# A change to a kernel

A Trainium2 kernel in raw Bass. Each change is traced through the code before it is run; then its result is given, and at the end why.

## The inputs

From the reference program:

~~~python
kernel_name = 'mk_recurrent_d2_jaxref_r4_d6d27f'
~~~

The reference program's inputs, by name, type and shape:

~~~text
L0_attn_x: float32 [4, 1024, 256]
L0_attn_proj_mat: float32 [16, 128]
L0_attn_wq: float32 [256, 256]
L0_attn_bq: float32 [256]
L0_attn_wk: float32 [256, 256]
L0_attn_bk: float32 [256]
L0_attn_wv: float32 [256, 256]
L0_attn_bv: float32 [256]
L0_attn_wo: float32 [256, 256]
L0_attn_bo: float32 [256]
L0_attn_ln1_g: float32 [256]
L0_attn_ln1_b: float32 [256]
L0_attn_w1: float32 [256, 1024]
L0_attn_b1: float32 [1024]
L0_attn_w2: float32 [1024, 256]
L0_attn_b2: float32 [256]
L0_attn_ln2_g: float32 [256]
L0_attn_ln2_b: float32 [256]
L0_ffn_W_r: float32 [256, 256]
L0_ffn_W_k: float32 [256, 256]
L0_ffn_W_v: float32 [256, 256]
L0_ffn_mu_r: float32 [256]
L0_ffn_mu_k: float32 [256]
L1_attn_W_in: float32 [1024, 256]
L1_attn_conv_w: float32 [512, 4]
L1_attn_conv_b: float32 [512]
L1_attn_W_xproj: float32 [48, 512]
L1_attn_W_dt: float32 [512, 16]
L1_attn_b_dt: float32 [512]
L1_attn_A_log: float32 [512, 16]
L1_attn_D_skip: float32 [512]
L1_attn_W_out: float32 [256, 512]
L1_ffn_gate_W: float32 [256, 8]
L1_ffn_gate_b: float32 [8]
L1_ffn_W1: float32 [8, 256, 512]
L1_ffn_b1: float32 [8, 512]
L1_ffn_W2: float32 [8, 512, 256]
L1_ffn_b2: float32 [8, 256]
L1_ffn_ln_gamma: float32 [256]
L1_ffn_ln_beta: float32 [256]
~~~

## The kernel

This version passes the check below. Parts that the changes do not touch are left out, as marked.

~~~python
import numpy as np
from contextlib import ExitStack
import concourse.bass as bass
from concourse import mybir
F32 = mybir.dt.float32
BF16 = mybir.dt.bfloat16
I32 = mybir.dt.int32
ALU = mybir.AluOpType
ACT = mybir.ActivationFunctionType
AX = mybir.AxisListType
B, L, D = 4, 1024, 256
P = 128
TB = L // P
NT = B * TB
KD = D // P
CH = 512
NC_ = L // CH
EPS = 1e-5
H, DH, M = 16, 16, 128
FF = 1024
MF = FF // P
ROUND = 1.5 * 2.0 ** 23
TURN = float(np.nextafter(np.float32(2 * np.pi), np.float32(0)))
RSQRT_SEED = float(0x5F3759DF)
E, HE = 8, 512
class Ring:
    def __init__(self, names, n):
        self.n = n
        self.of = {}
        self.uses = [0] * n
        for i, name in enumerate(names):
# ... lines 32 to 46 stand in the diff
    with ctx:
        def sb(name, shape, dt=F32):
            return ctx.enter_context(nc.sbuf_tensor(name, shape, dt))
        def sem(name):
            return ctx.enter_context(nc.semaphore(name))
        wq, wk, wv, wo = (sb(n, [P, KD, D]) for n in ("wq", "wk", "wv", "wo"))
        wr, wkk, wvv = (sb(n, [P, KD, D]) for n in ("wr", "wkk", "wvv"))
        w1 = sb("w1", [P, KD, FF])
        w2 = sb("w2", [P, MF, D])
        gate_w = sb("gate_w", [P, KD, E])
        proj = sb("proj", [P, 2, M])
        cols = sb("cols", [P, 8, KD])
        b1c = sb("b1c", [P, MF])
        omu = sb("omu", [P, 2, KD])
        ident = sb("ident_a", [P, P])
        halfpi = sb("halfpi", [P, 1])
        rnd = sb("rnd", [P, 1])
        brow = sb("brow", [1, 3 * D + E])
        bsp = sb("bsp", [1, 3, 3 * D + E], BF16)
        brs = sb("brs", [1, 3 * D + E])
        bias3 = sb("bias3", [3, 3 * D + E], BF16)
        ones3 = sb("ones3", [3, P], BF16)
        xin = sb("xin", [P, TB, D])
        xres = sb("xres", [P, TB, D])
        xn = sb("xn_a", [P, TB, D])
        xh = sb("xh", [P, TB, D])
        s1 = sb("s1", [P, TB, D])
        st = sb("st_a", [P, TB, 6])
        mv = sb("mv_a", [P, TB, 2])
        rs = sb("rs_a", [P, 4, TB])
        spare = sb("spare_a", [P, 1])
# ... lines 78 to 82 left out
        v = sb("v", [P, TB, D])
# ... lines 84 to 100 left out
        xin_in = sem("xin_in"); xres_in = sem("xres_in"); stored = sem("stored")
        full = [sem(f"full{i}") for i in range(3)]
        dve = sem("dve_chain")
        xn_ok = sem("xn_ok"); x2_ok = sem("x2_ok"); xh_ok = sem("xh_ok"); s1_ok = sem("s1_ok")
        tr_ok = sem("tr_ok"); qk_ok = sem("qk_ok"); v_ok = sem("v_ok")
        turns_ok = sem("turns_ok"); rr_ok = sem("rr_ok"); ra_ok = sem("ra_ok")
        feat_ok = sem("feat_ok"); feat_used = sem("feat_used")
        kv_ok = sem("kv_ok"); kvs_ok = sem("kvs_ok"); kv_turned = sem("kv_turned"); at_ok = sem("at_ok")
        h_ok = sem("h_ok"); mix_ok = sem("mix_ok"); th_ok = sem("th_ok")
        kr_ok = sem("kr_ok"); kact_ok = sem("kact_ok"); out_ok = sem("out_ok"); g_ok = sem("g_ok")
        x1_ok = sem("x1_ok"); xnT_ok = sem("xnT_ok"); lg_ok = sem("lg_ok")
        READ = {}
        for c in range(NC_):
            READ["xt", c] = (tr_ok, 6, c + 1)
            READ["x2", c] = (tr_ok, 6, c + 3)
            READ["xf", c] = (tr_ok, 6, c + 5)
            READ["w2", c] = (s1_ok, 4, c + 3)
            READ["xn", c] = (xnT_ok, 2, c + 1)
            for q in range(MF // 2):
                READ["h", c, q] = (h_ok, MF, c * MF // 2 + q + 1)
        for m in range(KD):
            READ["q", m] = (qk_ok, 4, m + 1)
            READ["k", m] = (qk_ok, 4, m + 3)
            READ["kk", m] = (kr_ok, 2, m + 1)
        for i in range(2):
            READ["v", i] = (v_ok, 2, i + 1)
            READ["wo", i] = (s1_ok, 4, i + 1)
            READ["r", i] = (th_ok, 2, i + 1)
            READ["vv", i] = (out_ok, 2, i + 1)
        for n in range(16):
            READ["kf", n] = (rr_ok, 32, n + 1)
            READ["qf", n] = (rr_ok, 32, n + 17)
# ... lines 133 to 145 stand in the diff
            def _(sp):
                def load(dst, src):
                    sp.dma_start(dst, src).then_inc(w_in, 16)
                tokens = lambda ap: ap.rearrange("(t p) d -> p t d", p=P)
                sp.dma_start(xin[:, :, :], tokens(g["x"][0])).then_inc(xin_in, 16)
                load(ident[:, :], g["ident"])
                with nc.allow_non_contiguous_dma(reason="vectors by channel, once"):
                    for i, n in enumerate(("bq", "bk", "ln1_g", "ln1_b", "ln2_g", "ln2_b", "mu_r", "mu_k")):
                        load(cols[:, i, :], g[n].rearrange("(k p) -> p k", p=P))
                    load(b1c[:, :], g["b1"].rearrange("(k p) -> p k", p=P))
                for i, n in enumerate(("bv", "bo", "b2", "gate_b")):
                    load(brow[:, i * D:i * D + g[n].shape[0]], g[n].rearrange("(a n) -> a n", a=1))
                for t, n in ((wq, "wq"), (wk, "wk"), (wv, "wv"), (wo, "wo"), (wr, "W_rT"), (wkk, "W_kT"), (wvv, "W_vT"),
                             (w1, "w1"), (w2, "w2"), (gate_w, "gate_W")):
                    load(t[:, :, :], g[n].rearrange("(k p) n -> p k n", p=P))
                sp.wait_ge(zeroed, 1)
                for r in range(4):
                    for e in range(2):
                        load(proj[32 * r + 16 * e:32 * r + 16 * e + 16, e, :], g["proj"])
                sp.wait_ge(bias_split, 6)
                for i in range(3):
                    sp.dma_start(bias3[i:i + 1, :], bsp[:, i, :]).then_inc(bias_in, 16)
                def batch(b, last):
                    sp.dma_start(xres[:, :, :], tokens(g["x"][b])).then_inc(xres_in, 16)
                    if not last:
                        sp.wait_ge(tr_ok, b * 6 + 4)
                        sp.dma_start(xin[:, :, :], tokens(g["x"][b + 1])).then_inc(xin_in, 16)
                    sp.wait_ge(x1_ok, b + 1)
                    sp.dma_start(tokens(g["mx_s"][bass.ds(b * L, L), D:2 * D]), s1[:, :, :]).then_inc(stored, 16)
                    sp.wait_ge(xh_ok, b * 2 * TB + 2 * TB)
                    sp.dma_start(tokens(g["xn1_s"][b]), xh[:, :, :]).then_inc(stored, 16)
                    sp.wait_ge(xnT_ok, b * NC_ + NC_)
                    sp.dma_start(g["xn1T_s"][b], kr[:, :, :]).then_inc(stored, 16)
# ... lines 179 to 185 stand in the diff
                nc.gpsimd.memset(halfpi[:, :], float(np.float32(np.pi / 2))).then_inc(prep, 1)
                nc.gpsimd.memset(rnd[:, :], ROUND).then_inc(prep, 1)
                nc.gpsimd.memset(ones3[:, :], 1.0).then_inc(prep, 1)
                nc.gpsimd.memset(kv[:, :, :, :, :], 0.0).then_inc(prep, 1)
                nc.gpsimd.memset(xnT[:, :, 0:1], 0.0).then_inc(prep, 1)
                with pool.Fori(0, B) as b:
# ... lines 192 to 198 stand in the diff
                    if ready:
                        ready(t)
                    v_.bn_stats(st[:, t, :], src[:, t, :]).then_inc(dve, 1)
                link(TB)
                v_.memset(spare[:, :], 0.0).then_inc(dve, 1)
                for t in range(TB):
                    v_.bn_aggr(mv[:, t, :], st[:, t, :]).then_inc(dve, 1)
                link(TB + 1)
                var, y, y2, h = (rs[:, i, :] for i in range(4))
                v_.tensor_scalar(var, mv[:, :, 1], EPS, None, ALU.add).then_inc(dve, 1)
                link(1)
                v_.tensor_scalar(h.bitcast(I32), var.bitcast(I32), 1, None, ALU.logical_shift_right).then_inc(dve, 1)
# ... lines 211 to 224 stand in the diff
                    v_.tensor_scalar(dst[:, t, :], src[:, t, :], mv[:, t, 0:1], rs[:, 1, t:t + 1],
                                     ALU.subtract, ALU.mult).then_inc(ok, 1)
            @block.vector
            def _(dv):
                v_ = nc.vector
                dv.wait_ge(w_in, 16 * (1 + 9 + 4 + 10 + 8))
                src = brow
                for i in range(3):
                    v_.tensor_copy(bsp[:, i, :], src[:, :]).then_inc(bias_split, 1)
                    dv.wait_ge(bias_split, 2 * i + 1)
                    v_.tensor_tensor(brs[:, :], src[:, :], bsp[:, i, :], ALU.subtract).then_inc(bias_split, 1)
                    dv.wait_ge(bias_split, 2 * i + 2)
                    src = brs
                v_.tensor_scalar(omu[:, :, :], cols[:, 6:8, :], -1.0, 1.0, ALU.mult, ALU.add).then_inc(prep, 1)
                v_.tensor_scalar(proj[:, :, :], proj[:, :, :], float(np.float32(1 / (8 * np.pi))), None, ALU.mult).then_inc(prep, 1)
                dv.wait_ge(prep, 7)
                def evac_attention(b, q):
                    dv.wait_ge(feat_used, b * 32 + 16 + 4 * q + 4)
                    v_.tensor_copy(aT[:, q // 2, (q % 2) * CH:(q % 2 + 1) * CH], atp[:, :]).then_inc(at_ok, 1)
                four = lambda ap, i: ap[:, 4 * i:4 * i + 4, :].rearrange("p t d -> p (t d)")
                def input_norms(b, link):
                    dv.wait_ge(xin_in, b * 16 + 16)
                    layer_norm_stats(v_, link, xin)
# ... lines 248 to 258 stand in the diff
                            v_.tensor_scalar(dst[:, k, :], xnT[:, k, 0:L], omu[:, i, k:k + 1], None, ALU.mult).then_inc(dve, 1)
                    link(2 * KD)
                    for i, dst in enumerate((xr, xk)):
# ... lines 262 to 270 stand in the diff
                            g_ = (s - 6) // 4
                            bank = sums[g_ % 2]
                            dv.wait_ge(feat_used, b * 32 + 4 * g_ + 4)
                            v_.tensor_copy(kvs[:, :], bank[:, 0:2 * M]).then_inc(kvs_ok, 1)
                            dv.wait_ge(kv_turned, b * 4 + g_ + 1)
                            for e in range(2):
                                turned = bank[:, (2 + e) * M:(3 + e) * M].rearrange("p (i c d) -> p i c d", i=2, c=2)
                                v_.tensor_scalar(kv[:, 2 * g_:2 * g_ + 2, e, :, DH * e:DH * e + DH], turned[:, :, :, DH * e:DH * e + DH],
                                                 1.0 / M, None, ALU.mult).then_inc(kv_ok, 1)
                        dv.wait_ge(turns_ok, b * 32 + s + 1)
                        if s >= 2:
                            dv.wait_ge(feat_ok, b * 64 + 2 * (s - 1))
                        v_.scalar_tensor_tensor(rr[:, s % 2, :], turns[:, :], ROUND, slot(*job)[:, :],
                                                ALU.subtract, ALU.subtract).then_inc(rr_ok, 1)
                        dv.wait_ge(rr_ok, b * 32 + s + 1)
                        v_.tensor_scalar(ra[:, s % 2, :].bitcast(I32), rr[:, s % 2, :].bitcast(I32), 0x7FFFFFFF, None, ALU.bitwise_and).then_inc(ra_ok, 1)
# ... lines 287 to 292 stand in the diff
                    dv.wait_ge(s1_ok, b * 4 + 2)
                    layer_norm_stats(v_, link, s1)
                    normalise(v_, xh, s1, xh_ok)
                    if not last:
                        dv.wait_ge(xh_ok, b * 2 * TB + TB)
                        input_norms(b + 1, link)
                        dv.wait_ge(x2_ok, b * TB + 2 * TB)
                    for c in range(NC_):
                        wait_full(dv, b, "w2", c)
                        v_.tensor_tensor(four(s1, c), slot("w2", c)[:, :], four(s1, c), ALU.add).then_inc(s1_ok, 1)
                    for i in range(2):
                        wait_full(dv, b, "vv", i)
                        dv.wait_ge(th_ok, b * 2 + i + 1)
                        v_.scalar_tensor_tensor(four(v, i), four(v, i), 1.0, slot("vv", i)[:, :], ALU.add, ALU.mult).then_inc(out_ok, 1)
                    dv.wait_ge(s1_ok, b * 4 + 4)
                    for i in range(2):
                        dv.wait_ge(g_ok, b * 2 + i + 1)
                        v_.tensor_tensor(four(s1, i), four(s1, i), four(v, i), ALU.mult).then_inc(dve, 1)
                    link(2)
                    dv.wait_ge(xres_in, b * 16 + 16)
                    v_.tensor_tensor(s1[:, :, :], s1[:, :, :], xres[:, :, :], ALU.add).then_inc(x1_ok, 1)
# ... lines 314 to 329 stand in the diff
            @block.scalar
            def _(ac):
                A = nc.scalar.activation
                def copy_transposed(b, name, c, dst, ok, **scale):
                    wait_full(ac, b, name, c)
                    for k in range(KD):
                        i = A(dst(k), slot(name, c)[:, k * CH:(k + 1) * CH], ACT.Identity, **{n: f(k) for n, f in scale.items()})
# ... lines 337 to 343 stand in the diff
                        copy_transposed(b, "x2", c, lambda k: x2T[:, k, c * CH:(c + 1) * CH], tr_ok,
                                        scale=lambda k: cols[:, 2, k:k + 1], bias=lambda k: cols[:, 3, k:k + 1])
                    for i, (name, dst) in enumerate((("q", qT), ("k", kT))):
# ... lines 347 to 352 stand in the diff
                        if s:
                            ac.wait_ge(rr_ok, b * 32 + s)
                        A(turns[:, :], slot(*job)[:, :], ACT.Identity, bias=rnd[:, :]).then_inc(turns_ok, 1)
                    whole_turns(0)
                    for s in range(32):
                        if s < 31:
                            whole_turns(s + 1)
                        ac.wait_ge(rr_ok, b * 32 + s + 1)
                        if s >= 2:
                            ac.wait_ge(feat_used, b * 32 + s - 1)
                        A(fs[:, s % 2, :], rr[:, s % 2, :], ACT.Sin, scale=-TURN).then_inc(feat_ok, 1)
                        ac.wait_ge(ra_ok, b * 32 + s + 1)
                        A(fc[:, s % 2, :], ra[:, s % 2, :], ACT.Sin, scale=-TURN, bias=halfpi[:, :]).then_inc(feat_ok, 1)
# ... lines 366 to 371 stand in the diff
                    for c in range(NC_):
                        copy_transposed(b, "xf", c, lambda k: x2T[:, k, c * CH:(c + 1) * CH], tr_ok,
                                        scale=lambda k: cols[:, 4, k:k + 1], bias=lambda k: cols[:, 5, k:k + 1])
                    for c in range(NC_):
                        for q in range(MF // 2):
                            wait_full(ac, b, "h", c, q)
                            if c and not q:
                                wait_full(ac, b, "w2", c - 1)
                            for j in range(2):
                                i = A(qkh[:, 2 * q + j, :], slot("h", c, q)[:, j * CH:(j + 1) * CH], ACT.Relu,
                                      bias=b1c[:, 2 * q + j:2 * q + j + 1])
                            i.then_inc(h_ok, 1)
# ... lines 384 to 391 stand in the diff
                pe.wait_ge(w_in, 16 * (1 + 9 + 4 + 10 + 8))
                pe.wait_ge(prep, 7)
                pe.wait_ge(bias_in, 48)
                def done(ins, *job):
                    ins.then_inc(full[ring.of[job][0]], 1)
                def transposes(b, name, c, src):
                    wait_slot(pe, b, name, c)
                    for k in range(KD):
                        for t in range(4):
                            i = nc.tensor.transpose(slot(name, c)[:, k * CH + t * P:k * CH + (t + 1) * P],
                                                    src[:, 4 * c + t, k * P:(k + 1) * P], ident[:, :])
                    done(i, name, c)
                def by_channel(b, job, w, x, m):
                    wait_slot(pe, b, *job)
                    for c in range(NC_):
                        for k in range(KD):
                            i = mm(slot(*job)[:, c * CH:(c + 1) * CH], w[:, k, m * P:(m + 1) * P], x[:, k, c * CH:(c + 1) * CH],
                                   start=(k == 0), stop=(k == KD - 1))
                    done(i, *job)
                def by_token(b, job, x, w, bias, nk=KD):
                    wait_slot(pe, b, *job)
                    for t in range(4):
                        out = slot(*job)[:, t * D:(t + 1) * D]
                        for k in range(nk):
                            i = mm(out, x(k, t), w[:, k, :], start=(k == 0), stop=(k == nk - 1 and bias is None))
# ... lines 417 to 423 stand in the diff
                    for c in range(NC_):
                        pe.wait_ge(x2_ok, b * TB + 4 * c + 4)
                        transposes(b, "x2", c, xin)
                    pe.wait_ge(tr_ok, b * 6 + 4)
                    for m in range(KD):
                        by_channel(b, ("q", m), wq, x2T, m)
                    for m in range(KD):
# ... lines 431 to 441 stand in the diff
                                t = 2 * tp + tt
                                ins = mm(slot("kf", s)[:, i * CH + tt * 2 * M:i * CH + (tt + 1) * 2 * M],
                                         kT[r:r + 32, mt, t * P:(t + 1) * P], proj[r:r + 32, :, :].rearrange("p e m -> p (e m)"),
                                         start=True, stop=True)
                        done(ins, "kf", s)
                    def query_turns(s):
                        mt, c, j, e = s // 8, s // 4 % 2, s // 2 % 2, s % 2
                        wait_slot(pe, b, "qf", s)
                        for i in range(2):
                            r = 32 * (2 * j + i)
                            ins = mm(slot("qf", s)[:, i * CH:(i + 1) * CH], proj[r:r + 32, e, :], qT[r:r + 32, mt, c * CH:(c + 1) * CH],
                                     start=True, stop=True)
                        done(ins, "qf", s)
                    def key_sums(s):
                        mt, j, tp = s // 8, s // 4 % 2, s % 4
                        pe.wait_ge(feat_ok, b * 64 + 2 * s + 2)
                        if s == 0:
                            pe.wait_ge(v_ok, b * 2 + 2)
                        g_ = s // 4
                        if tp == 0 and g_ >= 2:
                            pe.wait_ge(kv_ok, b * 8 + 2 * g_ - 2)
                        for tt in range(2):
                            for i in range(2):
                                for cs, f in enumerate((fs, fc)):
                                    pair = mt * 4 + 2 * j + i
                                    r = 32 * (2 * i + cs)
# ... lines 468 to 496 left out
                        if s % 4 == 2 and 6 <= s <= 18:
                            turn_sums((s - 6) // 4)
                        if u >= 16:
                            attend(u - 16).then_inc(feat_used, 1)
                    pe.wait_ge(at_ok, b * 4 + 4)
                    for i in range(2):
                        by_token(b, ("wo", i), lambda k, t: aT[:, k, (4 * i + t) * P:(4 * i + t + 1) * P], wo, 1)
                    pe.wait_ge(mix_ok, b * 4 + 4)
                    for i in range(2):
                        by_token(b, ("r", i), lambda k, t: xr[:, k, (4 * i + t) * P:(4 * i + t + 1) * P], wr, None)
                    for m in range(KD):
                        by_channel(b, ("kk", m), wkk, xk, m)
                    for c in range(NC_):
                        pe.wait_ge(xh_ok, b * 2 * TB + 4 * c + 4)
                        transposes(b, "xf", c, xh)
                    for c in range(NC_):
                        pe.wait_ge(tr_ok, b * 6 + 5 + c)
                        for q in range(MF // 2):
                            wait_slot(pe, b, "h", c, q)
                            for j in range(2):
                                m = 2 * q + j
                                for k in range(KD):
                                    ins = mm(slot("h", c, q)[:, j * CH:(j + 1) * CH], w1[:, k, m * P:(m + 1) * P],
                                             x2T[:, k, c * CH:(c + 1) * CH], start=(k == 0), stop=(k == KD - 1))
                            done(ins, "h", c, q)
                        pe.wait_ge(h_ok, b * MF + (c + 1) * MF // 2)
                        by_token(b, ("w2", c), lambda k, t: qkh[:, k, t * P:(t + 1) * P], w2, 2, MF)
# ... lines 524 to 529 stand in the diff
                    wait_slot(pe, b, "gate")
                    pe.wait_ge(xnT_ok, b * 2 + 2)
                    for t in range(TB):
                        out = slot("gate")[:, t * E:(t + 1) * E]
                        for k in range(KD):
                            mm(out, kr[:, k, t * P:(t + 1) * P], gate_w[:, k, :], start=(k == 0), stop=False)
# ... lines 536 to 541 stand in the diff
NBB, NCB, NH, NU = 3, 4, 3, KI + 1
FIRST = ([("x", 0, c) for c in range(NC_)] + [("x", 1, c) for c in range(NC_)]
         + [(k, m, c) for m in range(2) for k in ("conv", "z") for c in range(NC_)]
         + [(k, m, c) for k in ("x", "conv", "z") for m in range(2, KI) for c in range(NC_)]
         + [("bc", 0, c) for c in range(NC_)] + [("dt", 0, c) for c in range(NC_)])
FILL = {
    (0, 3): ("dt", 1, 0, 0), (0, 4): ("dt", 1, 1, 0),
    (0, 5): ("out", 0, 0, 0), (0, 6): ("out", 0, 0, 1), (0, 7): ("out", 0, 1, 0), (0, 8): ("out", 0, 1, 1),
    (0, 9): ("out", 0, 2, 0), (0, 10): ("out", 0, 2, 1), (0, 11): ("out", 0, 3, 0), (0, 12): ("out", 0, 3, 1),
    (0, 13): ("x", 0, 0, 0), (0, 14): ("x", 0, 1, 0), (0, 15): ("conv", 0, 0, 0),
    (1, 0): ("conv", 0, 0, 1), (1, 1): ("conv", 0, 1, 0), (1, 3): ("conv", 0, 1, 1),
    (1, 4): ("dt", 2, 0, 0), (1, 5): ("dt", 2, 1, 0), (1, 6): ("z", 0, 0, 0), (1, 7): ("z", 0, 1, 0),
    (1, 8): ("x", 1, 0, 0), (1, 9): ("x", 1, 1, 0),
    (1, 10): ("conv", 1, 0, 0), (1, 11): ("conv", 1, 0, 1), (1, 12): ("conv", 1, 1, 0), (1, 13): ("conv", 1, 1, 1),
    (1, 14): ("z", 1, 0, 0), (1, 15): ("z", 1, 1, 0),
    (2, 0): ("x", 2, 0, 0), (2, 1): ("x", 2, 1, 0),
    (2, 3): ("conv", 2, 0, 0), (2, 4): ("conv", 2, 0, 1), (2, 5): ("conv", 2, 1, 0), (2, 6): ("conv", 2, 1, 1),
    (2, 7): ("dt", 3, 0, 0), (2, 8): ("dt", 3, 1, 0), (2, 9): ("x", 3, 0, 0), (2, 10): ("x", 3, 1, 0),
    (2, 11): ("conv", 3, 0, 0), (2, 12): ("conv", 3, 0, 1), (2, 13): ("conv", 3, 1, 0), (2, 14): ("conv", 3, 1, 1),
    (2, 15): ("z", 2, 0, 0), (3, 0): ("z", 2, 1, 0),
    (3, 4): ("bc", 0, 0, 0), (3, 5): ("bc", 0, 0, 1), (3, 6): ("bc", 0, 1, 0), (3, 7): ("bc", 0, 1, 1),
    (3, 9): ("dt", 0, 0, 0), (3, 10): ("dt", 0, 1, 0), (3, 11): ("z", 3, 0, 0), (3, 12): ("z", 3, 1, 0),
}
PIECES = {"x": 1, "z": 1, "dt": 1, "conv": 2, "bc": 2, "out": 2}
TILES = (("conv", 0), ("z", 0), ("conv", 1), ("z", 1), ("conv", 2), ("conv", 3), ("z", 2), ("z", 3))
NQT = len(TILES)
def batch_of(b, kind, m):
# ... lines 569 to 571 left out
def half_jobs():
    at = {}
    for kind, m, c in FIRST:
        at[0, kind, m, c] = len(at)
    for b in range(B):
        for step in sorted(FILL):
            kind, m, c, piece = FILL[step]
            t = batch_of(b, kind, m)
            if 0 <= t < B and piece == PIECES[kind] - 1:
                at[t, kind, m, c] = len(at)
    for c in range(4):
        at[B - 1, "out", 0, c] = len(at)
    return at
# ... lines 585 to 587 left out
def phase_me(nc, g):
    AT = half_jobs()
    with ExitStack() as ctx:
# ... lines 591 to 597 left out
        def part(of, at, shape, dt=F32):
            n = int(np.prod(shape))
            v = of[:, at:at + n]
# ... lines 601 to 632 left out
        so = sb("m_so", [P, TB, D])
# ... lines 634 to 643 left out
        def table(shape, dt=F32):
            at = taken[0]
            taken[0] += int(np.prod(shape))
            assert taken[0] <= 8 * L
            return part(late, at, shape, dt)
# ... lines 649 to 657 left out
        def tile(shape):
            at = at_e[0]
            at_e[0] += int(np.prod(shape))
            assert at_e[0] <= 10 * L
            return part(late, at, shape)
        rr = tile([4, 2 * D]); out1 = tile([3, 2 * D]); mx = tile([4, 2 * D]); f = tile([6, D])
        xsT = tile([2, KD * P]); hs = tile([2, HE]); hT = tile([2, HE])
        st = sb("st_e", [P, 2, GROUP, 6]); mv = sb("mv_e", [P, 2, GROUP, 2]); rs = sb("rs_e", [P, 4, GROUP]); spare = sb("spare_e", [P, 1])
        Q = [ctx.enter_context(nc.psum_tensor(f"m_Q{i}", [P, 2, CH], F32)) for i in range(4)]
        pT1, pM1, pM2, pT2 = Q
        dA, du, _, Y = (q[:, :, :].rearrange("p a b -> p (a b)") for q in Q)
# ... lines 669 to 671 left out
        bc_st = sem("m_bc_stored"); stored = sem("m_stored")
# ... lines 673 to 686 left out
        def tile_at(b, kind, m):
            return b * NQT + TILES.index((kind, m))
# ... lines 689 to 692 left out
        with nc.Block() as block:
            @block.sync
            def _(sp):
# ... lines 696 to 729 left out
                def store_out(b):
                    sp.wait_ge(x_read, AT[b, "out", 0, 3] + 1)
                    sp.dma_start(g["mx_s"][b * L:(b + 1) * L, 0:D].rearrange("(t p) d -> p t d", p=P), so[:, :, :]).then_inc(stored, 16)
# ... lines 733 to 774 left out
            def _(pool):
# ... lines 776 to 793 left out
                def silu(b, kind, m):
# ... lines 795 to 797 left out
                    nc.gpsimd.tensor_tensor(dst, dst, sig[:, q % 2, :], ALU.mult).then_inc(silu_ok, 1)
                def rate(t):
                    pool.wait_ge(soft_ok, 2 * t + 2)
                    nc.gpsimd.tensor_tensor(dt[:, t % 2, :], dt[:, t % 2, :], soft[:, :], ALU.add).then_inc(dt_ok, 1)
                def times_c(b, i):
# ... lines 803 to 807 left out
                    nc.gpsimd.tensor_tensor(pr[:, n % NH, :], h[:, n % NH, :], cb[:, n % NCB, :], ALU.mult).then_inc(pr_ok, 1)
# ... lines 809 to 854 left out
                pool.wait_ge(stored, 16 * B)
                def index(r, n, i):
                    return bass.IndirectOffsetOnAxis(ap=ext[:, r, n, i:i + 1], axis=0)
                for n in range(NTILE):
# ... lines 859 to 861 left out
                    nc.gpsimd.indirect_dma_start(rr[:, n % 4, 0:D], None, g["xn1_s"].rearrange("b n d -> (b n) d"), index(0, n, 0)).then_inc(r_in[n % 4], 16)
# ... lines 863 to 865 left out
                for n in range(NTILE + 8):
                    if n < NTILE:
# ... lines 868 to 870 left out
                        nc.gpsimd.indirect_dma_start(rr[:, n % 4, :], None, g["r1_s"], index(1, n, 0)).then_inc(r_in[n % 4], 16)
                    if 0 <= n - 4 < NTILE:
                        if n - 4 >= 4:
                            pool.wait_ge(fin, 2 * (n - 8) + 2)
                        nc.gpsimd.indirect_dma_start(mx[:, n % 4, :], None, g["mx_s"], index(1, n - 4, 1)).then_inc(mx_in[n % 4], 16)
                    if n >= 8:
                        pool.wait_ge(fin, 2 * (n - 8) + 2)
                        nc.gpsimd.indirect_dma_start(g["og_s"], index(1, n - 8, 2), f[:, (n - 8) % 6, :], None).then_inc(og_out[(n - 8) % 6], 16)
            @block.scalar
            def _(ac):
# ... lines 881 to 886 left out
                def evacuate(b, kind, m, c):
                    at = AT[b, kind, m, c]
                    t = b * KI + m
                    ac.wait_ge(x_full, at + 1)
                    src = X[at % 2]
# ... lines 892 to 917 left out
                    else:
                        if b:
                            ac.wait_ge(stored, 16 * b)
                        A(so[:, 2 * c:2 * c + 2, :].rearrange("p t d -> p (t d)"), src[:, :], ACT.Identity).then_inc(x_read, 1)
                def sigmoid(b, kind, m, link):
# ... lines 923 to 925 left out
                    if link == 0:
# ... lines 927 to 930 left out
                    elif link == 1:
# ... lines 932 to 936 left out
                def softplus(t, link):
                    if link == 0:
# ... lines 939 to 1052 left out
                for kind, m, c in FIRST:
                    evacuate(0, kind, m, c)
                    if c and (kind, m) in TILES:
                        for link in range(3):
                            sigmoid(0, kind, m, link)
                for link in range(2):
                    softplus(0, link)
# ... lines 1060 to 1116 left out
            def _(dv):
# ... lines 1118 to 1124 left out
                v_.tensor_scalar(acol[:, :, :], acol[:, :, :], -1.0, None, ALU.mult).then_inc(a_ok, 1)
                for m in range(KI):
                    for k in range(DC):
                        v_.tensor_scalar(tapd[:, m, k, :], ident[:, :], taps[:, m, k:k + 1], None, ALU.mult).then_inc(diag_ok, 1)
                    v_.tensor_scalar(skipd[:, m, :], ident[:, :], vecs[:, 1, m:m + 1], None, ALU.mult).then_inc(diag_ok, 1)
# ... lines 1130 to 1136 left out
                def route():
                    dv.wait_ge(rt_act, 1)
                    step(v_.tensor_reduce(m8, ex, AX.X, ALU.add))
                    step(v_.reciprocal(m8, m8))
                    step(v_.tensor_tensor(ex, ex, over_e(m8, NT), ALU.mult))
# ... lines 1142 to 1153 left out
                    for r in range(2):
# ... lines 1155 to 1162 left out
                        step(v_.tensor_tensor_scan(flat(inc), flat(keep), flat(tot), 0.0, ALU.mult, ALU.add))
                        step(v_.tensor_tensor(tot, inc, tot, ALU.subtract))
                        step(v_.tensor_scalar(cnt[:, 0, :], inc[:, :, NT - 1], 1.0 / P, (P / 2 - 0.5) / P, ALU.mult, ALU.add))
                        step(v_.tensor_scalar(cnt[:, 0, :], cnt[:, 0, :], ROUND, ROUND, ALU.add, ALU.subtract))
                        step(v_.tensor_tensor_scan(cnt[:, 1, :], one8, cnt[:, 0, :], 0.0, ALU.mult, ALU.add))
                        step(v_.tensor_tensor(cnt[:, 2, :], cnt[:, 1, :], cnt[:, 0, :], ALU.subtract))
                        step(v_.tensor_scalar(cnt[:, 2, :], cnt[:, 2, :], float(P), None, ALU.mult))
                        step(v_.tensor_tensor(a8, R0[:, 0:NT * E].rearrange("p (t e) -> p t e", e=E), tot.rearrange("p e t -> p t e"), ALU.add))
                        step(v_.tensor_tensor(a8, a8, over_t(cnt[:, 2, :], NT), ALU.add))
                        step(v_.tensor_tensor(a8, a8, oh, ALU.mult))
                        step(v_.tensor_reduce(posf, a8, AX.X, ALU.add))
                        step(v_.tensor_copy(pos[:, r, :], posf))
                        step(v_.tensor_tensor(jge, jidx, over_t(cnt[:, 1, :], NTILE), ALU.is_ge))
                        step(v_.tensor_reduce(jf, jge, AX.X, ALU.add))
# ... lines 1177 to 1187 left out
                def drive(t):
# ... lines 1189 to 1192 left out
                    v_.tensor_tensor(du[:, :], dt[:, t % 2, :], u[:, t % NU, :], ALU.mult).then_inc(du_ok, 1)
                def times_b(n):
# ... lines 1195 to 1199 left out
                    v_.tensor_tensor(dB[:, n % 2, :], du[:, :], bb[:, n % NBB, :], ALU.mult).then_inc(dB_ok, 1)
                def scan(n):
# ... lines 1202 to 1205 left out
                    v_.tensor_tensor_scan(h[:, n % NH, :], dA[:, :], dB[:, n % 2, :], 0.0, ALU.mult, ALU.add).then_inc(h_ok, 1)
                def gate(t):
# ... lines 1208 to 1211 left out
                    v_.tensor_tensor(yT[:, t % KI, :], zs[:, t % NU, :], Y[:, :], ALU.mult).then_inc(yg_ok, 1)
# ... lines 1213 to 1216 left out
                for n in range(B * STEPS):
# ... lines 1218 to 1222 left out
                    if n >= NS and n % NS == 1:
                        gate(n // NS - 1)
                gate(B * KI - 1)
                def boost(n):
# ... lines 1227 to 1230 left out
                    v_.scalar_tensor_tensor(out1[:, n % 3, 0:D], pM2[:, n % 2, 0:D], 0.5, rr[:, n % 4, 0:D], ALU.mult, ALU.add).then_inc(row_ok, 1)
                    v_.scalar_tensor_tensor(out1[:, n % 3, D:], pM2[:, n % 2, 0:D], w, rr[:, n % 4, 0:D], ALU.mult, ALU.add).then_inc(row_ok, 1)
                    dv.wait_ge(row_ok, 2 * n + 2)
                    v_.memset(spare[:, 0:1], 0.0).then_inc(m2c, 1)
                c = [0]
                def link(ins):
                    ins.then_inc(ln, 1)
                    c[0] += 1
                    dv.wait_ge(ln, c[0])
                def fuse(n):
# ... lines 1241 to 1245 left out
                    v_.scalar_tensor_tensor(dst, pM2[:, (NTILE + n) % 2, 0:D], w, rr[:, n % 4, D:], ALU.mult, ALU.add).then_inc(m2c, 1)
                    dv.wait_ge(m2c, NTILE + n + 1)
                    link(v_.bn_stats(st[:, n // 3 % 2, n % 3, :], dst))
                    link(v_.bn_aggr(mv[:, n // 3 % 2, n % 3, :], st[:, n // 3 % 2, n % 3, :]))
                def normalise(q):
                    var, y, y2 = (rs[:, i, :] for i in range(3))
                    link(v_.tensor_scalar(var, mv[:, q % 2, :, 1], EPS, None, ALU.add))
                    link(v_.tensor_scalar(y2.bitcast(I32), var.bitcast(I32), 1, None, ALU.logical_shift_right))
                    link(v_.tensor_scalar(y.bitcast(I32), y2.bitcast(I32), -1.0, RSQRT_SEED, ALU.mult, ALU.add))
                    for _ in range(4):
                        link(v_.tensor_tensor(y2, y, y, ALU.mult))
                        link(v_.scalar_tensor_tensor(y2, y2, -0.5, var, ALU.mult, ALU.mult))
                        link(v_.scalar_tensor_tensor(y, y2, 1.5, y, ALU.add, ALU.mult))
                    for i in range(GROUP):
                        dst = f[:, (q * GROUP + i) % 6, :]
                        v_.scalar_tensor_tensor(dst, dst, mv[:, q % 2, i, 0:1], gamma[:, 0, :], ALU.subtract, ALU.mult).then_inc(ln, 1)
                    c[0] += GROUP
                    dv.wait_ge(ln, c[0])
                    for i in range(GROUP):
                        dst = f[:, (q * GROUP + i) % 6, :]
                        v_.scalar_tensor_tensor(dst, dst, y[:, i:i + 1], gamma[:, 1, :], ALU.mult, ALU.add).then_inc(fn, 1)
                def finish(n):
# ... lines 1268 to 1270 left out
                    v_.tensor_tensor(dst, dst, mx[:, n % 4, 0:D], ALU.mult).then_inc(fin, 1)
                    dv.wait_ge(fin, 2 * n + 1)
                    v_.tensor_tensor(dst, dst, mx[:, n % 4, D:], ALU.add).then_inc(fin, 1)
# ... lines 1274 to 1284 left out
            def _(pe):
# ... lines 1286 to 1290 left out
                def half_job(b, kind, m, c, piece=0):
                    at = AT[b, kind, m, c]
                    dst = X[at % 2]
                    if piece == 0 and at >= 2:
                        pe.wait_ge(x_read, at - 1)
# ... lines 1296 to 1318 left out
                    if piece == PIECES[kind] - 1:
                        assert at == done[0]
                        done[0] += 1
                        ins.then_inc(x_full, 1)
                def skip_term(t):
# ... lines 1324 to 1327 left out
                    for c in range(NC_):
                        mm(half(Y, c), skipd[:, t % KI, :], half(u[:, t % NU, :], c), start=True, stop=False, skip_group_check=True)
                def add_state(n):
                    pe.wait_ge(pr_ok, n + 1)
                    for c in range(NC_):
# ... lines 1333 to 1449 left out
~~~

## The check

Each version is built for the chip and then run in the instruction-level simulator with its race detector on. The run must end, and the outputs must be finite and agree with the reference within bounds. A version can fail by a data race, a semaphore race, a deadlock, NaN or inf, wrong values, a read of memory that it has not written, or a refusal by the build. The simulator fills memory that was never written with NaN and refuses most reads of bytes that still belong to an earlier tile.

## Change 1, to the kernel above

~~~diff
--- before.py
+++ after.py
@@ -32,15 +32,17 @@
             s = i % n
             self.of[name] = (s, self.uses[s])
             self.uses[s] += 1
-JOBS_A = (
+PRE = (
     [("xt", c) for c in range(NC_)] + [("x2", c) for c in range(NC_)]
     + [("q", m) for m in range(KD)] + [("k", m) for m in range(KD)] + [("v", i) for i in range(2)]
-    + [("kf", n) for n in range(16)] + [("qf", n) for n in range(16)]
+)
+BODY = (
+    [("kf", n) for n in range(16)] + [("qf", n) for n in range(16)]
     + [("wo", i) for i in range(2)] + [("r", i) for i in range(2)] + [("kk", m) for m in range(KD)] + [("xf", c) for c in range(NC_)]
     + [j for c in range(NC_) for j in [("h", c, q) for q in range(MF // 2)] + [("w2", c)]]
     + [("vv", i) for i in range(2)]
-    + [("xn", c) for c in range(NC_)] + [("gate",)]
 )
+JOBS_A = BODY + PRE + [("xn", c) for c in range(NC_)] + [("gate",)]
 def phase_a(nc, g):
     ring = Ring(JOBS_A, 3)
     ctx = ExitStack()
@@ -133,13 +135,28 @@
         READ["gate",] = (lg_ok, 1, 1)
         def slot(*job):
             return W[ring.of[job][0]]
+        first = [sum(ring.of[j][0] == s for j in PRE) for s in range(3)]
         def wait_full(e, b, *job):
             s, use = ring.of[job]
-            e.wait_ge(full[s], b * ring.uses[s] + use + 1)
+            if job in PRE:
+                if isinstance(b, int) and b == 0:
+                    e.wait_ge(full[s], sum(ring.of[j][0] == s for j in PRE[:PRE.index(job) + 1]))
+                    return
+                b = b - 1
+            elif job in (("xn", 0), ("xn", 1), ("gate",)) and isinstance(b, int):
+                use -= first[s]
+            e.wait_ge(full[s], b * ring.uses[s] + first[s] + use + 1)
         def wait_slot(e, b, *job):
-            at = JOBS_A.index(job)
-            if at >= 3:
-                s, per, k = READ[JOBS_A[at - 3]]
+            before = JOBS_A[JOBS_A.index(job) - 3] if JOBS_A.index(job) >= 3 else None
+            if job in PRE:
+                if isinstance(b, int) and b == 0:
+                    before = PRE[PRE.index(job) - 3] if PRE.index(job) >= 3 else None
+                elif before not in PRE:
+                    b = b - 1
+            elif isinstance(b, int) and before in PRE:
+                before = BODY[(JOBS_A.index(job) - 3) - len(PRE)]
+            if before:
+                s, per, k = READ[before]
                 e.wait_ge(s, b * per + k)
         with nc.Block() as block:
             @block.sync
@@ -179,7 +196,7 @@
                 with sp.Fori(0, B - 1) as b:
                     batch(b, False)
                 batch(B - 1, True)
-                sp.wait_ge(stored, 48 * B)
+                sp.wait_ge(stored, 48 * B + 48)
             @block.gpsimd
             def _(pool):
                 nc.gpsimd.memset(proj[:, :, :], 0.0).then_inc(zeroed, 1)
@@ -192,7 +209,7 @@
                     for m in range(KD):
                         pool.wait_ge(kr_ok, b * KD + m + 1)
                         nc.gpsimd.tensor_tensor(aT[:, m, :], kr[:, m, :], kr[:, m, :], ALU.mult).then_inc(kact_ok, 1)
-            LN_LINKS = 2 * TB + 1 + 3 + 16
+            LN_LINKS = 2 * TB + 1 + 3 + 9
             DVE_LINKS = 4 * LN_LINKS + 2 * KD + 2
             def layer_norm_stats(v_, link, src, ready=None):
                 for t in range(TB):
@@ -211,14 +228,12 @@
                 link(1)
                 v_.tensor_scalar(y.bitcast(I32), h.bitcast(I32), -1.0, RSQRT_SEED, ALU.mult, ALU.add).then_inc(dve, 1)
                 link(1)
-                for _ in range(4):
+                for _ in range(3):
                     v_.tensor_tensor(y2, y, y, ALU.mult).then_inc(dve, 1)
                     link(1)
-                    v_.tensor_tensor(y2, y2, var, ALU.mult).then_inc(dve, 1)
+                    v_.scalar_tensor_tensor(y2, y2, -0.5, var, ALU.mult, ALU.mult).then_inc(dve, 1)
                     link(1)
-                    v_.tensor_scalar(y2, y2, -0.5, 1.5, ALU.mult, ALU.add).then_inc(dve, 1)
-                    link(1)
-                    v_.tensor_tensor(y, y, y2, ALU.mult).then_inc(dve, 1)
+                    v_.scalar_tensor_tensor(y, y2, 1.5, y, ALU.add, ALU.mult).then_inc(dve, 1)
                     link(1)
             def normalise(v_, dst, src, ok):
                 for t in range(TB):
@@ -248,11 +263,7 @@
                     normalise(v_, xn, xin, xn_ok)
                     layer_norm_stats(v_, link, xn, lambda t: dv.wait_ge(xn_ok, b * TB + t + 1))
                     normalise(v_, xin, xn, x2_ok)
-                def batch(b, last):
-                    n = [2 * LN_LINKS]
-                    def link(k):
-                        n[0] += k
-                        dv.wait_ge(dve, b * DVE_LINKS + n[0])
+                def mix(b, link):
                     dv.wait_ge(tr_ok, b * 6 + 2)
                     for i, dst in enumerate((xr, xk)):
                         for k in range(KD):
@@ -262,9 +273,15 @@
                         for k in range(KD):
                             v_.scalar_tensor_tensor(dst[:, k, :], xnT[:, k, 1:L + 1], cols[:, 6 + i, k:k + 1], dst[:, k, :],
                                                     ALU.mult, ALU.add).then_inc(mix_ok, 1)
+                def values(b):
                     for i in range(2):
                         wait_full(dv, b, "v", i)
                         v_.tensor_copy(four(v, i), slot("v", i)[:, :]).then_inc(v_ok, 1)
+                def batch(b, last):
+                    n = [2 * LN_LINKS + 2 * KD]
+                    def link(k):
+                        n[0] += k
+                        dv.wait_ge(dve, b * DVE_LINKS + n[0])
                     for s in range(32):
                         job = ("kf", s) if s < 16 else ("qf", s - 16)
                         if s % 4 == 2 and 6 <= s <= 18:
@@ -287,6 +304,7 @@
                         if s >= 21 and s % 4 == 1:
                             evac_attention(b, (s - 21) // 4)
                     evac_attention(b, 3)
+                    dv.wait_ge(stored, b * 48 + 48)
                     for i in range(2):
                         wait_full(dv, b, "wo", i)
                         v_.tensor_tensor(four(s1, i), slot("wo", i)[:, :], four(xn, i), ALU.add).then_inc(s1_ok, 1)
@@ -314,16 +332,21 @@
                     dv.wait_ge(x1_ok, b + 1)
                     layer_norm_stats(v_, link, s1)
                     normalise(v_, xh, s1, xh_ok)
+                    if not last:
+                        mix(b + 1, link)
+                        values(b + 1)
                     wait_full(dv, b, "gate")
                     v_.tensor_copy(g["lg"][:, bass.ds(b * TB, TB), :],
                                    slot("gate")[:, 0:TB * E].rearrange("p (t e) -> p t e", t=TB)).then_inc(lg_ok, 1)
-                    dv.wait_ge(stored, b * 48 + 48)
-                    assert n[0] == (DVE_LINKS if last else DVE_LINKS + 2 * LN_LINKS)
+                    assert n[0] == (DVE_LINKS if last else DVE_LINKS + 2 * LN_LINKS + 2 * KD)
                 chained = [0]
                 def first_link(k):
                     chained[0] += k
                     dv.wait_ge(dve, chained[0])
+                v_.memset(spare[:, :], 0.0).then_inc(stored, 48)
                 input_norms(0, first_link)
+                mix(0, first_link)
+                values(0)
                 with dv.Fori(0, B - 1) as b:
                     batch(b, False)
                 batch(B - 1, True)
@@ -337,7 +360,7 @@
                     i.then_inc(ok, 1)
                 ac.wait_ge(w_in, 16 * (1 + 9 + 4 + 10 + 8))
                 ac.wait_ge(prep, 7)
-                with ac.Fori(0, B) as b:
+                def before_features(b):
                     for c in range(NC_):
                         copy_transposed(b, "xt", c, lambda k: xnT[:, k, 1 + c * CH:1 + (c + 1) * CH], tr_ok)
                     for c in range(NC_):
@@ -347,6 +370,7 @@
                         for m in range(KD):
                             wait_full(ac, b, name, m)
                             A(dst[:, m, :], slot(name, m)[:, :], ACT.Identity, bias=cols[:, i, m:m + 1]).then_inc(qk_ok, 1)
+                def batch(b, last):
                     def whole_turns(s):
                         job = ("kf", s) if s < 16 else ("qf", s - 16)
                         wait_full(ac, b, *job)
@@ -366,6 +390,7 @@
                     for i in range(2):
                         wait_full(ac, b, "r", i)
                         A(v[:, 4 * i:4 * i + 4, :].rearrange("p t d -> p (t d)"), slot("r", i)[:, :], ACT.Tanh, scale=0.5).then_inc(th_ok, 1)
+                    ac.wait_ge(stored, b * 48 + 48)
                     for m in range(KD):
                         wait_full(ac, b, "kk", m)
                         A(kr[:, m, :], slot("kk", m)[:, :], ACT.Relu).then_inc(kr_ok, 1)
@@ -384,8 +409,14 @@
                     for i in range(2):
                         ac.wait_ge(out_ok, b * 2 + i + 1)
                         A(v[:, 4 * i:4 * i + 4, :], v[:, 4 * i:4 * i + 4, :], ACT.Silu, scale=0.5).then_inc(g_ok, 1)
+                    if not last:
+                        before_features(b + 1)
                     for c in range(NC_):
                         copy_transposed(b, "xn", c, lambda k: kr[:, k, c * CH:(c + 1) * CH], xnT_ok)
+                before_features(0)
+                with ac.Fori(0, B - 1) as b:
+                    batch(b, False)
+                batch(B - 1, True)
             @block.tensor
             def _(pe):
                 mm = nc.tensor.matmul
@@ -417,7 +448,7 @@
                         if bias is not None:
                             i = mm(out, ones3[:, :], bias3[:, bias * D:(bias + 1) * D], start=False, stop=True)
                     done(i, *job)
-                with pe.Fori(0, B) as b:
+                def before_features(b):
                     for c in range(NC_):
                         pe.wait_ge(xn_ok, b * TB + 4 * c + 4)
                         transposes(b, "xt", c, xn)
@@ -431,11 +462,13 @@
                         by_channel(b, ("k", m), wk, x2T, m)
                     for i in range(2):
                         by_token(b, ("v", i), lambda k, t: x2T[:, k, (4 * i + t) * P:(4 * i + t + 1) * P], wv, 0)
+                def batch(b, last):
                     def key_turns(s):
                         mt, j, tp = s // 8, s // 4 % 2, s % 4
                         wait_slot(pe, b, "kf", s)
                         if s == 0:
                             pe.wait_ge(qk_ok, b * 4 + 4)
+                            pe.wait_ge(v_ok, b * 2 + 2)
                         for tt in range(2):
                             for i in range(2):
                                 r = 32 * (2 * j + i)
@@ -524,6 +557,8 @@
                     pe.wait_ge(kact_ok, b * KD + KD)
                     for i in range(2):
                         by_token(b, ("vv", i), lambda k, t: aT[:, k, (4 * i + t) * P:(4 * i + t + 1) * P], wvv, None)
+                    if not last:
+                        before_features(b + 1)
                     for c in range(NC_):
                         pe.wait_ge(xh_ok, b * 2 * TB + TB + 4 * c + 4)
                         transposes(b, "xn", c, xh)
@@ -536,6 +571,10 @@
                         ins = mm(out, ones3[:, :], bias3[:, 3 * D:3 * D + E], start=False, stop=True)
                     done(ins, "gate")
                     pe.wait_ge(lg_ok, b + 1)
+                before_features(0)
+                with pe.Fori(0, B - 1) as b:
+                    batch(b, False)
+                batch(B - 1, True)
 DI, NS, DC, DR = 512, 16, 4, 16
 KI = DI // P
 STEPS = KI * NS
~~~

### Trace

1. Diff, in order.
- Job lists: the 10 jobs xt, x2, q, k, v become `PRE`; the rest up to vv becomes `BODY`; `JOBS_A = BODY + PRE + xn, xn, gate`, over the 3 PSUM slots `W`.
- `first`, `wait_full`, `wait_slot`: new arithmetic on `full[s]` and on the `READ` semaphores.
- SP tail: `stored` target becomes 48·B + 48.
- `LN_LINKS`: 16 becomes 9; the Newton loop has three rounds of three ops on `rs`.
- DVE: `mix` and `values` split out, touching `xr`, `xk`, `v`; the `stored` wait moves before the wo addition; a memset on `spare` adds 48 to `stored`.
- ACT: `before_features` split out; a `stored` wait before `kr` is written.
- PE: `before_features` split out; a `v_ok` wait in `key_turns`; batch b+1's PRE is issued between vv and xn of batch b.

2. Ring numbers. BODY: 32 turns (0–31), wo 32–33, r 34–35, kk 36–37, xf 38–39, h 40–43, w2 44, h 45–48, w2 49, vv 50–51. PRE: xt 52–53, x2 54–55, q 56–57, k 58–59, v 60–61. Then xn 62–63 and gate 64. Slots mod 3: xt0 1, xt1 2, x2₀ 0, x2₁ 1, q0 2, q1 0, k0 1, k1 2, v0 0, v1 1, xn0 2, xn1 0, gate 1. So `first` = [3, 4, 3].

3. Does `wait_full` count right? After the prologue `full` is [3,4,3]. kf0 of batch 0 waits `full[0]` ≥ 0+3+0+1 = 4, the next increment. PRE of batch b+1 has b reduced by one, giving b·uses + first + use + 1, matching its place in batch b's sequence. In the last batch PRE is absent, and `use -= first[s]` removes exactly those jobs for xn and gate. These counts agree.

4. Do the DVE link counts close? One layer norm uses 8 + 9 + 1 + 1 + 1 + 9 = 29 links, and `LN_LINKS` = 16+1+3+9 = 29. The prologue consumes 2·29 + 2·KD, equal to the starting `n`. A middle batch adds 29 (xh), 58 (`input_norms`), 2, 29 and 2·KD, which is `DVE_LINKS`. The last batch ends at 2·29+2·KD+29+2+29 = `DVE_LINKS`, so the assertion holds. The Newton step `(-0.5·y²·var + 1.5)·y` is algebraically the old one with three rounds instead of four.

5. Can `stored` be met by the wrong increments? In batch 0 the waits for 48 are met by the memset's 48. SP's three stores of batch 0 come after `x1_ok` ≥ 1, which follows DVE's wait, and ACT's wait precedes the `g_ok` on which that x1 depends. Batch 1 waits for 96, so all three stores are in. SP's end, 48·4+48 = 240, equals the total. No ambiguity.

6. Is `wait_slot` right for PRE? Prologue, b = 0 integer: the first three have no predecessor; x2₁ takes PRE[0] = xt0 and waits `tr_ok` ≥ 1. In the loop, xt0 (52) has predecessor 49 = w2₁, not in PRE, so b+1 is reduced to b: `s1_ok` ≥ 4b+4, correct. x2₁ (55) has predecessor xt0 with b+1 kept: `tr_ok` ≥ 6(b+1)+1, correct.

7. Is it right for xn and gate in the loop? These jobs are not in PRE, so the first branch is skipped. The second, `elif isinstance(b, int) and before in PRE`, applies only to the last batch, where b = 3 (xn0 then uses BODY[49], correct). For the loop variable neither branch changes anything, and `e.wait_ge(s, b * per + k)` runs with batch b.
- xn0 has predecessor k1: `qk_ok` ≥ 4b+4. In trip b = 0 that is 4. The k1 in slot 2 belongs to batch b+1, whose read brings `qk_ok` to 8.
- xn1 has predecessor v0: `v_ok` ≥ 2b+1 = 1; the read that matters brings it to 3.
- gate has predecessor v1: `v_ok` ≥ 2b+2 = 2 instead of 4.
The first trip's targets were all reached by the prologue, since `key_turns(0)` already waits `qk_ok` ≥ 4 and `v_ok` ≥ 2. These waits are therefore empty.

8. Does another line order xn1's write after DVE's read of v0 in slot 0? PE, b = 0: after v1 comes `pe.wait_ge(xh_ok, b * 2 * TB + TB + 4 * c + 4)`, that is 12 for c = 0 and 16 for c = 1, then `transposes`. DVE: `normalise(v_, xh, s1, xh_ok)` raises `xh_ok` to 16, and only afterwards do `mix(b + 1, link)` and `values(b + 1)` run. `values` holds the read `v_.tensor_copy(four(v, i), slot("v", i)[:, :])`. So the event that releases xn1 is earlier in DVE's stream than the read of v0. PE's own waits inside `by_token` for v0 and v1 name q1 and k0 (`qk_ok` 6 and 7), not v0. No printed wait stands between.

9. How does the schedule go? After `xh_ok` = 16, DVE still has eight [128, 1024] operations in `mix`, while PE needs only to finish its PRE jobs and xn0's transposes before writing slot 0. ACT does not hold PE back here: xn1's wait does not name `xnT_ok`. The Trainium skill's architecture overview says that engines run in parallel and a matmul does not block a copy on VectorE without a semaphore. Its PSUM page adds that a TensorE write and a VectorE read in one bank and quadrant raise a collision. Both orders are open, and an early xn1 puts transposed xn data into `v`.

10. Is slot 2 ordered? k1's reader is ACT's `A(dst[:, m, :], slot(name, m)[:, :], ...)`. PE's v1 waits only for k0's read, and `xh_ok` comes from DVE. So xn0's write against ACT's read of k1 is unordered as well, though the long DVE chain may often hide it. For gate, `xnT_ok` ≥ 2b+2 follows ACT's xn copies, which do not wait for DVE's `values`, so v1 in slot 1 is unordered too.

11. Does a deadlock come earlier? `values` waits for v0 and v1, which PE issues after q and k reads on ACT; ACT reaches them after its Silu, which needs `out_ok`, already raised by DVE. PE's `xh_ok` waits precede nothing that DVE needs for `xh`. Batch 0 can reach its end. Buffer aliases lie in omitted lines and are not needed for the finding.

12. Forecast. `full`, the link counts and `stored` all close. Three slot waits in the loop name batch b where batch b+1's PRE jobs hold the slots. xn0 over k1 and xn1 over v0 are unordered with the reads, already in the first loop trip. Wrong values would be a consequence; the race detector should object first, with a data race in PSUM.

Verdict before the run: it fails with a data race (chance of passing: 4 in 100).

### Result

The version failed with a data race.

~~~text
PsumBankConflict: PSUM bank conflict (core 0): PE WRITE(work2) and the earlier Activation READ(work2) both use PSUM bank 4, partitions 0-31, and nothing orders them: the earlier instruction is Activation instruction #146 and engine PE is only synchronized with Activation instructions through #145.
Prior Instruction I-1910 : ACT Activation wait:S[full2]>=R[Activation_tmp_1907] out=[dt.float32@qkh_set+3072:[[4096, 128], [1, 1024]]] in=[dt.float32@work2_set:[[1024, 128], [1, 1024]], dt.float32@cols_set+3:[[16, 128], [1, 1]], 1, 0] func=ActivationFunctionType.Identity  update:S[qk_ok]++1
Current Instruction I-3198 :  PE Matmult wait:S[qk_ok]>=R[PE_tmp_2322] out=[dt.float32@work2_set:[[1024, 128], [1, 128]]] in=[dt.float32@ident_a_set:[[128, 128], [1, 128]], dt.float32@xh_set:[[2048, 128], [1, 128]]] start_tensor_calc=True stop_tensor_calc=True is_transpose=True tile_size=(128, 128) tile_position=(0, 0) 
~~~

## Trying a fix

Steps 7 and 10 found it: I-3198 is xn0's transpose into work2; I-1910 is ACT's k1 read (#146, raising qk_ok). PE needs batch b+1's count. wait_slot also names wrong last-batch occupants: slots 2, 0, 1 held vv0, vv1, w2₁, not w2₁, vv0, vv1.

~~~diff
--- before.py
+++ after.py
@@ -154,6 +154,9 @@
                 elif before not in PRE:
                     b = b - 1
-            elif isinstance(b, int) and before in PRE:
-                before = BODY[(JOBS_A.index(job) - 3) - len(PRE)]
+            elif before in PRE:
+                if isinstance(b, int):
+                    before = [j for j in BODY if ring.of[j][0] == ring.of[job][0]][-1]
+                else:
+                    b = b + 1
             if before:
                 s, per, k = READ[before]
~~~

In the loop, xn0 waits qk_ok ≥ 4b+8, xn1 v_ok ≥ 2b+3 and gate v_ok ≥ 2b+4. ACT and DVE raise these from PRE jobs that PE issued earlier, and neither needs xn or gate first, so no deadlock follows. The last batch now names each slot's real occupant, already ordered through xh_ok. The remaining risk is a second race in buffers whose aliases are left out, as xr, xk and v now live across the batch boundary. Chance of passing: 80 in 100.

The patched version passed the check.

The pass confirms that waits counted for batch b+1 remove the reported race without deadlock. The patch cures the fault and keeps the early PRE jobs; xn and gate now wait for reads of the slots they overwrite. The last-batch branch was not tested alone, and PE's `xh_ok` waits already ordered those occupants, so it corrects names rather than a race. The patched version was not run on a chip.

## Why change 1 failed

Rule, from the code: the read of the job that last filled a slot must be ordered before the next write to it. A slot wait does this when it names that job and counts the read of that job's batch; where another wait already orders the read, as `xh_ok` does in the last batch, the slot wait need not. Before the change xn0, xn1 and gate followed w2₁, vv0 and vv1 of their own batch in their slots, so plain b was right.

A chip is exposed too: the Trainium skill's PSUM page says a TensorE write and a ScalarE read in one bank and quadrant at once raise an error, and such reads mostly return wrong data. The chip was not run.

The trace in hindsight. Step 7 decided it, and step 10 named the reported pair.

Step 7 is false in "xn0 then uses BODY[49], correct": BODY[49] is w2₁, in slot 1 (49 mod 3), while slot 2's last user in the final batch is vv0, index 50. The patched version names vv0; PE's `xh_ok` waits, after DVE's vv reads, ordered it already.

The failing run settles xn0 over k1. The races of xn1 over v0 and gate over v1 (steps 8 and 10) were not named by the message; the patched version orders both by the same `b = b + 1`.

To carry over. When jobs of the next batch are moved ahead of the current batch's last jobs in a shared ring, recompute for each following job which job and which batch's read frees its slot, and check the wait's number against the count already reached. Do the same for a final batch that leaves the moved jobs out.
